# A change to a kernel

A Trainium2 kernel in raw Bass. Each change is traced through the code before it is run; then its result is given, and at the end why.

## The inputs

From the reference program:

~~~python
kernel_name = 'mk_seq_preln_d4_jaxref_r8_e7dad8'
~~~

The reference program's inputs, by name, type and shape:

~~~text
L0_attn_x: float32 [1, 2048, 128]
L0_attn_decay_logit: float32 [128]
L0_attn_W: float32 [128, 128]
L0_attn_b: float32 [128]
L0_attn_conv_w: float32 [128, 1, 5]
L0_attn_conv_b: float32 [128]
L0_ffn_gate_w: float32 [16, 128]
L0_ffn_w1: float32 [16, 128, 64]
L0_ffn_w3: float32 [16, 128, 64]
L0_ffn_w2: float32 [16, 64, 128]
L1_attn_W_qkv: float32 [128, 384]
L1_attn_ln_gamma: float32 [8]
L1_attn_ln_beta: float32 [8]
L1_attn_W_proj: float32 [128, 128]
L1_attn_b_proj: float32 [128]
L1_ffn_gate_w: float32 [16, 128]
L1_ffn_w_gate: float32 [16, 128, 64]
L1_ffn_w_up: float32 [16, 128, 64]
L1_ffn_w_down: float32 [16, 64, 128]
L1_ffn_ws_gate: float32 [128, 64]
L1_ffn_ws_up: float32 [128, 64]
L1_ffn_ws_down: float32 [64, 128]
L2_attn_W_qkva: float32 [384, 128]
L2_attn_gamma: float32 [128]
L2_ffn_Wg: float32 [128, 8]
L2_ffn_bg: float32 [8]
L2_ffn_W1: float32 [8, 128, 256]
L2_ffn_b1: float32 [8, 256]
L2_ffn_W2: float32 [8, 256, 128]
L2_ffn_b2: float32 [8, 128]
L3_attn_proj_mat: float32 [8, 128]
L3_attn_wq: float32 [128, 128]
L3_attn_bq: float32 [128]
L3_attn_wk: float32 [128, 128]
L3_attn_bk: float32 [128]
L3_attn_wv: float32 [128, 128]
L3_attn_bv: float32 [128]
L3_attn_wo: float32 [128, 128]
L3_attn_bo: float32 [128]
L3_attn_ln1_g: float32 [128]
L3_attn_ln1_b: float32 [128]
L3_attn_w1: float32 [128, 512]
L3_attn_b1: float32 [512]
L3_attn_w2: float32 [512, 128]
L3_attn_b2: float32 [128]
L3_attn_ln2_g: float32 [128]
L3_attn_ln2_b: float32 [128]
L3_ffn_W1: float32 [128, 512]
L3_ffn_b1: float32 [512]
L3_ffn_W2: float32 [512, 128]
L3_ffn_b2: float32 [128]
~~~

## The kernel

This version passes the check below. Parts that the changes do not touch are left out, as marked.

~~~python
from contextlib import ExitStack
import numpy as np
import concourse.bass as bass
from concourse import mybir
F32 = mybir.dt.float32
F32R = mybir.dt.float32r
BF16 = mybir.dt.bfloat16
U32 = mybir.dt.uint32
ALU = mybir.AluOpType
ACT = mybir.ActivationFunctionType
AX = mybir.AxisListType
P = 128
T = 2048
CH = 512
NC = T // CH
# ... lines 16 to 33 left out
RAW = [
    ("ident", 128), ("wt0", 128), ("mean_q", 32), ("mean_k", 32), ("spread_q", 128), ("spread_k", 128), ("wqk1", 256), ("proj", 128), ("iota", 16),
    ("head_of_4", 4), ("head_mask", NH), ("decay", 1), ("convw", TAPS), ("b0", 1), ("convb", 1), ("ln_g1", 1),
    ("ln_b1", 1), ("bproj", 1), ("gamma2", 1), ("bg2", 1), ("b1_2", 16), ("bq4", 4), ("bk4", 4),
# ... lines 38 to 95 left out
for _f in FFNS:
# ... lines 97 to 100 left out
    _f.lag = 5 if _f is FFN2 else 3
ROUTED = {f.norm: f for f in FFNS if f.experts}
def build(nc, x_in, w_split, w_exact, w_raw, out):
    with ExitStack() as ctx:
# ... lines 105 to 181 left out
        def raw(name, a=0, n=None):
            o, w = RAW_AT[name]
            return WR[:, o + a:o + a + (w - a if n is None else n)]
        ident = raw("ident")
# ... lines 186 to 264 left out
        proj_sb = sem("proj_sb")
        ks_high = sem("ks_high")
        ks_ready = sem("ks_ready")
# ... lines 268 to 307 left out
        def front_dve(v, chain, n, c, pos):
# ... lines 309 to 364 left out
            if pos == 5 and n != 3:
                v.wait_ge(logits_tok, r + 1)
                src = Rv
                if n == 5:
                    if c == 0:
                        chain(nc.vector.tensor_copy(bg_row, R[:, CH - 8:CH]))
                    chain(nc.vector.tensor_tensor(re, Rv, bcast(bg_row.unsqueeze(1), [P, TL, E]), ALU.add))
# ... lines 372 to 388 left out
            if pos == 9:
                v.wait_ge(chosen, r + 1)
                chain(nc.vector.tensor_reduce(den[:, :], top[:, :, 0:K], AX.X, ALU.add))
                if n == 3:
                    chain(nc.vector.tensor_scalar(den[:, :], den[:, :], 1e-20, None, ALU.add))
# ... lines 394 to 408 left out
        def front_pool(g, chain, n, c, pos):
            m = count(n, c)
            sbase = m + max(0, m - count(6, 0)) if n <= 6 else m + NC
            if pos == 0 or pos == 1 and n == 6:
# ... lines 413 to 416 left out
                if on_act:
                    nc.gpsimd.tensor_scalar(nm[:, :], mv[:, :, 0], -1.0, 0.0, ALU.mult, ALU.add)
                if n == 4:
                    chain(nc.gpsimd.tensor_scalar(ve[:, :], mv[:, :, 1], float(P), 1e-24 * EPS, ALU.mult, ALU.max))
                else:
                    chain(nc.gpsimd.tensor_scalar(ve[:, :], mv[:, :, 1], 1.0, EPS, ALU.mult, ALU.add))
# ... lines 423 to 427 left out
        def front_act(a, chain, n, c, pos):
            m = count(n, c)
            on_act = (n, c) in ON_ACT
            if pos == 1 and on_act:
                a.wait_ge(rstd_ready, m + 1)
                a.wait_ge(norm_turned, m)
                for j in range(TL):
                    i = nc.scalar.activation(XN[:, j, :], X[:, c * TL + j, :], ACT.Identity, scale=rs[:, j:j + 1],
                                             bias=nb[:, j:j + 1])
                i.then_inc(xn_ready_act, 1)
            if pos == 2:
# ... lines 439 to 446 left out
                elif n in (6, 7):
                    g_, b_ = ("g1_3", "e1_3") if n == 6 else ("g2_3", "e2_3")
                    nc.scalar.activation(X32[:, :], norm_bank(n, c)[:, :], ACT.Identity, scale=raw(g_), bias=raw(b_))\
# ... lines 450 to 486 left out
        def first_rstd(g, chain, c):
            g.wait_ge(stats_ready, c + 1)
            w = slice(c * TL, c * TL + TL)
            chain(nc.gpsimd.tensor_scalar(ve0[:, w], mv0[:, w, 1], 1.0, EPS, ALU.mult, ALU.add))
            if c >= NORM_ON_ACT:
                nc.gpsimd.tensor_scalar(nm0[:, w], mv0[:, w, 0], -1.0, 0.0, ALU.mult, ALU.add)
# ... lines 493 to 513 left out
        def first_normalise_act(a, c):
            a.wait_ge(rstd_ready, c + 1)
            for j in range(c * TL, c * TL + TL):
                i = nc.scalar.activation(Z[:, j, :], X[:, j, :], ACT.Identity, scale=rs0[:, j:j + 1],
                                         bias=nb0[:, j:j + 1])
# ... lines 519 to 523 left out
        def first_scan(v, c):
# ... lines 525 to 527 left out
            nc.vector.tensor_tensor_scan(S0[:, c * CH:(c + 1) * CH], bcast(a_dec, [P, CH]), XF0[c],
                                         0.0 if c == 0 else S0[:, c * CH - 1:c * CH], ALU.mult, ALU.add).then_inc(ema_ready, 1)
# ... lines 530 to 543 left out
        def taps_act(a, chain):
            for k in range(TAPS):
                nc.scalar.activation(MADE[:, P * (1 + k):P * (2 + k)], ident, ACT.Copy, scale=raw("convw", k, 1))
            chain(nc.scalar.activation(MADE[:, 0:P], raw("wt0"), ACT.Copy, scale=one_minus_a))
# ... lines 548 to 554 left out
        def centre_weights(v, chain):
            w3 = raw("wqk1").rearrange("p (g d) -> p g d", d=HD)
            made = buf[8][:, 0:2 * P]
            chain(nc.vector.tensor_reduce(wmean[:, :], w3, AX.X, ALU.add))
# ... lines 559 to 567 left out
        def head_weights(g, chain):
            for row, dst in (("ln_g1", key_g), ("ln_b1", key_b)):
                i = nc.gpsimd.tensor_scalar(dst, raw("head_of_4"), raw(row), 1.0, ALU.mult, ALU.mult)
            chain(i)
        def phase_products(g, chain):
            for j in range(4):
                i = nc.gpsimd.tensor_scalar(WM32[:, j * P:(j + 1) * P], raw("proj"), raw("head_of_4", j, 1),
                                            1.0 / (float(np.sqrt(HD)) * 2.0 * float(np.pi)), ALU.mult, ALU.mult)
            chain(i)
        def phase_parts(g, chain, k):
            wm = WM[:, :, :].rearrange("p j m -> p (j m)")
            rows = slice(32 + 64 * k, 64 + 64 * k)
            if k == 0:
                chain(nc.gpsimd.tensor_scalar(wm, WM32, 1.0, 0.0, ALU.mult, ALU.add))
# ... lines 582 to 589 left out
        def negated_weights(g, chain):
# ... lines 591 to 594 left out
            nc.gpsimd.tensor_scalar(WMN[:, :], WM[:, :, :].rearrange("p j m -> p (j m)").bitcast(F32), -1.0, 0.0,
                                    ALU.mult, ALU.add).then_inc(phase_weights, 1)
# ... lines 597 to 603 left out
        def front_pe(pe, n, c, pos):
            m = count(n, c)
            if pos == 2:
# ... lines 607 to 614 left out
                elif norm_bank(n, c) is R:
# ... lines 616 to 669 left out
        def tail_dve(v, chain, t, c):
# ... lines 671 to 673 left out
            if t == 6:
                nc.vector.tensor_tensor(tiles(Z, c), tiles(Z, c), Yv, ALU.add).then_inc(res_done, 1)
            elif t == 7:
                chain(nc.vector.tensor_tensor(tiles(Z, c), tiles(Z, c), Yv, ALU.add))
                nc.vector.tensor_tensor(tiles(X, c), tiles(X, c), tiles(Z, c), ALU.add).then_inc(res_done, 1)
            else:
                nc.vector.tensor_tensor(tiles(X, c), tiles(X, c), Yv, ALU.add).then_inc(res_done, 1)
# ... lines 681 to 696 left out
        def deep_of(f):
            return f is FFN2
# ... lines 699 to 731 left out
        def hooks(f, c, b, hook, tail_late):
            if late_start(f, c, b) and f is FFN2:
# ... lines 734 to 759 left out
        def ffn_activate(a, f, c, b):
# ... lines 761 to 766 left out
            else:
                if in_stage(f, c, b, 4):
                    a.wait_ge(h_ready, n - 3)
                nc.scalar.activation(act_out(f, n), G[n % 2][:, :], ACT.Relu, bias=raw("b1_2", b, 1))\
                    .then_inc(act_done, 1)
        def taken_early(f, c, b):
            return f is FFN1 and c == 0 and b < 2
        def ffn_pe(pe, f, c, hook):
            if c == 0 and f is FFN1:
                pe.wait_ge(o_copied, NU)
            elif c == 0:
                if f is FFN2:
# ... lines 779 to 818 left out
            for b in range(f.blocks):
                if not late_start(f, c, b - 1) and not taken_early(f, c, b):
                    up(c, b)
                if late_start(f, c, b):
                    up(c, 1)
                    if f is FFN0:
# ... lines 825 to 828 left out
                for at_ in lagged(f, c, b, f.lag):
                    down(*at_)
                    if f is FFN0 and at_ == (NC - 1, f.blocks - 3):
                        attn_scores(pe, 0)
                    if f is FFN1 and at_ == (NC - 1, f.blocks - 3):
                        scan_pe(pe, 0)
                    if f is FFN2 and at_ == (NC - 1, f.blocks - 4):
# ... lines 836 to 839 left out
        def ffn_act(a, chain, f, c, hook):
            if c == 0:
                if f is FFN2:
                    a.wait_ge(yt_ready, count(4, 0))
                elif f is FFN0:
# ... lines 845 to 856 left out
            def result(c):
                yt_free(a, f.tail, c)
                a.wait_ge(down_done, block_no(f, c, f.blocks - 1) + 1)
                nc.scalar.activation(YT[:, :], sum_bank(f, c), ACT.Identity, bias=zero).then_inc(yt_ready, 1)
# ... lines 861 to 871 left out
            if c == NC - 1:
                if f is FFN0:
                    nc.scalar.activation(early_tables[:, 0:1], zero, ACT.Exp)
                if f is FFN1:
                    scan_act(a, 0)
                if f is FFN2:
                    nc.scalar.activation(junk[:, 0:1], zero, ACT.Sin)
                result(c)
        def ffn_dve(v, chain, f, c, hook):
            if c == 0 and f is FFN1:
# ... lines 882 to 906 left out
            for b in range(f.blocks):
                if f is FFN0 and (c, b) == (0, 1):
# ... lines 909 to 918 left out
                if (c, b) == (NC - 1, f.blocks - 1):
                    for k in (2, 1):
                        low(nc.vector, v, f, block_no(f, c, f.blocks - k))
                    if f is FFN2:
                        lin_abs(v, 0)
                hooks(f, c, b, hook, 1)
        def low(e_, eng, f, n):
            eng.wait_ge(hh_ready, n + 1)
            if e_ is nc.vector and n:
# ... lines 928 to 932 left out
        def ffn_pool(g, chain, f, c, hook, work):
            for b in range(f.blocks):
                part = LATER_AT.get((c, b), -1) if f is FFN0 else -1
# ... lines 936 to 943 left out
                if f is FFN2 and (c, b) == (0, 6):
# ... lines 945 to 949 left out
                if f is FFN0 and (c, b) == (NC - 1, 5):
# ... lines 951 to 968 left out
        def stage0_act(a, chain, c, hook):
# ... lines 970 to 973 left out
            nc.scalar.activation(YT[:, :], (Y, SP)[c % 2][:, :], ACT.Identity, bias=bias0).then_inc(yt_ready, 1)
# ... lines 975 to 1009 left out
        WK = sb("WK", [P, 3, CH])
# ... lines 1011 to 1042 left out
        def attn_prepare_pe(pe, c, step):
# ... lines 1044 to 1058 left out
            if step == 2:
                pe.wait_ge(centred, 2 * c + 2)
                for j in range(TL):
                    for sq, name, at_ in ((sqq, "mean_q", 0), (sqk, "mean_k", NH)):
                        i = nc.tensor.matmul(R[:, j * GR + at_:j * GR + at_ + NH], sq[:, j * P:(j + 1) * P],
                                             raw(name, at_, NH), start=True, stop=True)
# ... lines 1065 to 1089 left out
        def attn_prepare_act(a, c, step):
# ... lines 1091 to 1099 left out
            if step == 2:
                a.wait_ge(var_full, c + 1)
                nc.scalar.activation(sdev, R[:, 0:TL * GR], ACT.Sqrt, bias=epsv).then_inc(var_read, 1)
# ... lines 1103 to 1128 left out
        def attn_prepare_dve(v, c, step):
# ... lines 1130 to 1137 left out
            if step == 5:
# ... lines 1139 to 1141 left out
                nc.vector.tensor_scalar(QN[c % 2], qc, raw("ln_g1"), raw("ln_b1"), ALU.mult, ALU.add)\
                    .then_inc(qk_ready, 1)
        def attn_keys(eng, c):
# ... lines 1145 to 1151 left out
            for j in ((0, 1) if eng is nc.scalar else (2, 3)):
                dst = KM[c % 2][:, j, :]
                if eng is nc.scalar:
                    i = eng.activation(dst, kc, ACT.Identity, scale=key_g[:, j:j + 1], bias=key_b[:, j:j + 1])
                else:
                    i = eng.tensor_scalar(dst, kc, key_g[:, j:j + 1], key_b[:, j:j + 1], ALU.mult, ALU.add)
            i.then_inc(keys_act if eng is nc.scalar else keys_pool, 1)
# ... lines 1159 to 1275 left out
        def attn_project_act(a, c):
            yt_free(a, 2, c)
            a.wait_ge(y_full, count_y(2, c) + 1)
            nc.scalar.activation(YT[:, :], Y[:, :], ACT.Identity, bias=raw("bproj")).then_inc(yt_ready, 1)
        def attn_project_pool(g, c):
# ... lines 1281 to 1285 left out
            nc.gpsimd.tensor_scalar(rbuf[0][:, :], A32w, 1.0, 0.0, ALU.mult, ALU.add).then_inc(ah_ready, 1)
# ... lines 1287 to 1420 left out
        def scan_dve(v, chain, c):
            v.wait_ge(sig_ready, c + 1)
            v.wait_ge(scan_in, 3 * c + 2)
            chain(nc.vector.tensor_tensor_scan(HS[c % 2], SIG[c % 2], SB[c % 2][1][:, :],
                                               0.0 if c == 0 else HS[(c - 1) % 2][:, CH - 1:CH], ALU.mult, ALU.add))
# ... lines 1426 to 1452 left out
            scan_act(a, 3)
            nc.scalar.activation(junk[:, 1:2], zero, ACT.Exp)
            front_act(a, None, 5, 0, 6)
        def gated_dve(v, chain):
            front_dve(v, chain, 4, 2, 0)
            scan_dve(v, chain, 0)
            scan_out(v, 0)
            tail_dve(v, chain, 3, 3)
            front_dve(v, chain, 4, 3, 0)
            tail_dve(v, chain, 4, 0)
            scan_dve(v, chain, 1)
            front_dve(v, chain, 4, 2, 3)
            scan_out(v, 1)
            front_dve(v, chain, 5, 0, 0)
            scan_dve(v, chain, 2)
            tail_dve(v, chain, 4, 1)
            front_dve(v, chain, 4, 3, 3)
            scan_out(v, 2)
            front_dve(v, chain, 5, 1, 0)
            front_dve(v, chain, 5, 0, 3)
            scan_dve(v, chain, 3)
            front_dve(v, chain, 5, 0, 5)
            tail_dve(v, chain, 4, 2)
            scan_out(v, 3)
            for pos in (7, 8, 9):
                front_dve(v, chain, 5, 0, pos)
            front_dve(v, chain, 5, 1, 1)
        def gated_pool(g, chain):
            for n, c in ((4, 2), (4, 3), (5, 0), (5, 1)):
                front_pool(g, chain, n, c, 0)
        UL = 16
        UP = UL // 2
        PALL = 2 * NC * UP
        TB = [GG, UU]
        def PB(cp):
            return Y if cp else R
        TURNED = [Y, TN]
        KVB = [SP, R]
        OB = [SP, R]
        RA = [S0[:, :]] + [B[:, 4 * k_:4 * k_ + 4, :].rearrange("p a b -> p (a b)") for k_ in range(3)]
        RB = [t_[:, 0:2 * CH] for t_ in RA]
        AB = [t_[:, 2 * CH:4 * CH] for t_ in RA]
        SN, CS = RB, AB
        P32 = [WK[:, 0, :], WK[:, 1, :]]
        FH, FL = wh("w1_2", 0, 4 * CH)
        V4 = STG[:, 0:2, :]
        A32 = VT3 = STG[:, 2, :]
        KS = [[t_[:, k:k + CH] for t_ in wh("keys_parts", 0, 2 * CH) for k in (0, CH)],
              [FH[:, k * CH:(k + 1) * CH] for k in range(4)]]
        TURN = 2.0 * float(np.pi)
        VSTEP = 4
        def proj_no(cp, s_):
            return min(cp, NC) * 5 + max(0, cp - NC) * 4 + s_
        def lin_proj_pe(pe, cp, s_):
            c = cp % NC
            xs = (chunk(XH, c, PAD), chunk(XL, c, PAD))
            k = proj_no(cp, s_)
            if s_ == 0:
                pe.wait_ge(xl_ready, count(6, c) + 1)
            if k:
                pe.wait_ge(proj_sb, k)
            else:
                pe.wait_ge(weights_sb, FFN2.router0 + NC)
            if cp and s_ == 0:
                pe.wait_ge(v4_ready, min(cp, NC))
            if cp > NC + 2 and s_ == 0:
                pe.wait_ge(yt_ready, count(6, cp - NC - 3) + 1)
            if s_ == VSTEP:
                mm3(PB(cp)[:, :], wh("wv3"), xs, True, True).then_inc(proj_full, 1)
            else:
                mm3(PB(cp)[:, :], wh("wk3" if cp < NC else "wq3", s_ * P), xs, True, True).then_inc(proj_full, 1)
        def lin_turn_pe(pe, cp):
            k = proj_no(cp, VSTEP)
            pe.wait_ge(proj_sb, k + 1)
            for j in range(TL):
                i = nc.tensor.transpose(PB(cp)[:, j * P:(j + 1) * P], VT3[:, j * P:(j + 1) * P], ident)
            i.then_inc(vt_turned, 1)
        def lin_turn_act(a, cp):
            k = proj_no(cp, VSTEP)
            a.wait_ge(vt_turned, cp + 1)
# ... lines 1533 to 1539 stand in the diff
                if cp >= 1:
                    a.wait_ge(vt_turned, cp)
                nc.scalar.activation(VT3[:, :], PB(cp)[:, :], ACT.Identity, bias=raw("bv")).then_inc(proj_sb, 1)
# ... lines 1543 to 1550 stand in the diff
            g.wait_ge(proj_sb, proj_no(cp, s_) + 1)
            if cp >= 2 and s_ == 0:
                g.wait_ge(t_full, UP * (cp - 1))
            dst, lo = KS[cp % 2][s_], slice(P // 2, P)
            if cp:
                nc.gpsimd.tensor_scalar(dst, P32[s_ % 2], 1.0, 0.0, ALU.mult, ALU.add).then_inc(ks_high, 1)
            else:
                nc.vector.tensor_copy(dst, P32[s_ % 2]).then_inc(ks_high, 1)
            g.wait_ge(ks_high, 4 * cp + s_ + 1)
            e_.tensor_tensor(dst[lo, :], P32[s_ % 2][lo, :], dst[lo, :].bitcast(F32), ALU.subtract)\
                .then_inc(ks_ready, 1)
            g.wait_ge(ks_ready, 4 * cp + s_ + 1)
        def lin_units(p):
            cp, n = p // UP, 2 * (p % UP)
            return [(2 * p + k, n // 4, (n + k) % 4) for k in range(2)]
        def lin_phases(pe, p):
            cp = p // UP
            if p >= PALL:
                return
            pe.wait_ge(ks_ready, 4 * cp + (4 if p % UP else 2))
            if p >= 2:
                pe.wait_ge(sin_ready, p - 1)
            def shift(sign):
                for k in range(2):
                    rows = slice(32 * k, 32 * k + 32)
                    nc.tensor.matmul(TB[p % 2][:, k * CH:(k + 1) * CH], SHIFT[sign][rows, :],
                                     ONES16[rows, :], start=sign == 0, stop=False)
            def phases(w, last):
                for k, (q, i_, g_) in enumerate(lin_units(p)):
                    dst = TB[p % 2][:, k * CH:(k + 1) * CH]
                    if cp < NC:
                        i = nc.tensor.matmul(dst, KS[cp % 2][g_][:, i_ * P:(i_ + 1) * P], w, start=False, stop=last)
                    else:
                        i = nc.tensor.matmul(dst, w[:, i_ * P:(i_ + 1) * P], KS[cp % 2][g_], start=False, stop=last)
                return i
            shift(0)
            phases(WM[:, :, :].rearrange("p j m -> p (j m)"), False)
            shift(1)
            phases(WMN[:, :], True).then_inc(t_full, 1)
        def lin_use_one(pe, p, s_, k):
            cp = p // UP
            q, i_, g_ = lin_units(p)[k]
            src = (CS, SN)[s_][p % 4][:, k * CH:(k + 1) * CH]
            rows = slice(32 * g_, 32 * g_ + 32)
            if cp < NC:
                i = nc.tensor.matmul(KVB[s_][rows, :], V4[:, cp % 2, i_ * P + 32 * g_:i_ * P + 32 * g_ + 32],
                                     src, start=q < 4, stop=q >= NC * UL - 4)
            else:
                i = nc.tensor.matmul(OB[cp % 2][rows, :], KVT[:, s_, i_, rows], src,
                                     start=i_ == 0 and s_ == 0, stop=i_ == 3 and s_ == 1)
            if s_ and k:
                i.then_inc(pair_used, 1)
        def lin_use(pe, p):
            cp, n = p // UP, p % UP
            pe.wait_ge(cos_ready, p + 1)
            if n == 0:
                if cp < NC:
                    pe.wait_ge(v4_ready, cp + 1)
                elif cp == NC:
                    pe.wait_ge(kv_ready, 1)
                elif cp >= NC + 2:
                    pe.wait_ge(oq_read, cp - NC - 1)
            if n:
                pe.wait_ge(sin_ready, p)
            for k in range(2):
                lin_use_one(pe, p, 0, k)
                if n:
                    lin_use_one(pe, p - 1, 1, k)
            if n == UP - 1:
                pe.wait_ge(sin_ready, p + 1)
                for k in range(2):
                    lin_use_one(pe, p, 1, k)
        def lin_abs(v, p):
            v.wait_ge(t_full, p + 1)
            if p >= 4:
                v.wait_ge(pair_used, p - 3)
            nc.vector.tensor_scalar(AB[p % 4].bitcast(U32), TB[p % 2][:, :].bitcast(U32), 0x7fffffff, None,
                                    ALU.bitwise_and).then_inc(ab_ready, 1)
        def lin_cos(a, p):
            nc.scalar.activation(CS[p % 4], AB[p % 4], ACT.Sin, scale=-TURN, bias=half_pi).then_inc(cos_ready, 1)
        def lin_sin(a, p):
            a.wait_ge(ab_ready, p + 1)
            nc.scalar.activation(SN[p % 4], TB[p % 2][:, :], ACT.Sin, scale=-TURN).then_inc(sin_ready, 1)
        def lin_pool(g, cp, hook):
            if cp == 0:
                body_start(g, 6, 0)
                nc.gpsimd.memset(KVT[:, :, :, :].rearrange("p s j m -> p (s j m)"), 0.0).then_inc(kvt_cleared, 1)
            for n in range(UP):
                if n == 1 and cp > NC:
                    project_pool(g, cp - NC - 1)
                if lin_projects(cp + 1, n - 1) is not None:
                    lin_split(nc.gpsimd, g, cp + 1, lin_projects(cp + 1, n - 1))
                lin_hooks(n, hook, 1, {0: (0,), 1: (1,)})
            if cp == 2 * NC - 1:
                project_pool(g, NC - 1)
        def lin_projects(cp, n):
            s_ = n - (1 if cp <= NC else 0)
            return s_ if cp < 2 * NC and 0 <= s_ < (5 if cp < NC else 4) else None
        def lin_early_pe(pe, b):
            if b == 0:
                pe.wait_ge(piece_ready, READY_AT["wo3"])
            if b % 2 == 0 and 2 <= b <= 10:
                lin_proj_pe(pe, 0, b // 2 - 1)
            if b == 12:
                lin_turn_pe(pe, 0)
        def lin_early_act(a, b):
# ... lines 1657 to 1663 stand in the diff
            if b % 2 == 1 and 3 <= b <= 9:
                lin_split(nc.vector, v, 0, (b - 3) // 2)
        def lin_hooks(n, hook, tail_at, steps):
            if n == tail_at:
                hook(-1)
            for pos in steps.get(n, ()):
                hook(pos)
        def lin_pe(pe, cp, hook):
            if cp == 0:
                body_start(pe, 6, 0)
                lin_phases(pe, 1)
            for n in range(UP):
                p = UP * cp + n
                lin_phases(pe, p + 2)
                if lin_projects(cp + 1, n) is not None:
                    lin_proj_pe(pe, cp + 1, lin_projects(cp + 1, n))
                if cp == NC and n == 0:
                    pe.wait_ge(kvf_ready, 1)
                    pe.wait_ge(proj_sb, proj_no(NC, 4))
                    pe.wait_ge(x32_ready, turned["norms"])
                    pe.wait_ge(res_done, turned["tails"])
                    for s_ in range(2):
                        for j in range(4):
                            i = nc.tensor.transpose(TURNED[s_][:, j * P:(j + 1) * P], V4[:, s_, j * P:(j + 1) * P], ident)
                    i.then_inc(kv_turned, 1)
                if n == 7 and cp + 1 < NC:
                    lin_turn_pe(pe, cp + 1)
                if p == PALL - 1:
                    for k in range(2):
                        ring_up(pe, k)
                lin_use(pe, p)
                if n == 4 and cp > NC:
                    project_pe(pe, cp - NC - 1)
                if cp < NC:
                    lin_hooks(n, hook, 1 if cp == 0 else 3, {2: (2,)})
                else:
                    lin_hooks(n, hook, 5, {3: (2,)})
        def lin_act(a, cp, hook):
            if cp == 0:
                body_start(a, 6, 0)
# ... lines 1704 to 1711 stand in the diff
                    for s_ in range(2):
                        i = nc.scalar.activation(V4[:, s_, :], KVB[s_][:, :], ACT.Copy, scale=1.0 / P)
                    i.then_inc(kvf_ready, 1)
                if n == 0 and cp > NC:
                    output_act(a, cp - NC - 1)
                if n == 5 and cp > NC:
                    project_act(a, cp - NC - 1)
                if n == 7 and cp + 1 < NC:
                    lin_turn_act(a, cp + 1)
                lin_hooks(n, hook, 3, {3: (2,)} if cp < NC else {4: (2,)})
            if cp == 2 * NC - 1:
                output_act(a, NC - 1)
        def lin_dve(v, chain, cp, hook):
            if cp == 0:
                body_start(v, 6, 0)
            for n in range(UP):
# ... lines 1728 to 1733 stand in the diff
                    for s_ in range(2):
                        for j in range(4):
                            at_ = lambda ap2: ap2.rearrange("p (g k d) -> p g k d", g=4, d=HD)[:, :, j, :]
                            i = nc.vector.tensor_copy(at_(KVT[:, s_, j, :]), at_(TURNED[s_][:, j * P:(j + 1) * P]))
                    i.then_inc(kv_ready, 1)
                if cp < NC:
                    lin_hooks(n, hook, 2 if cp == 0 else 4, {0: (0,), 1: (1,), 2: (11,), 6: (3,)})
                else:
                    lin_hooks(n, hook, 7, {0: (0,), 2: (1,), 6: (3,)})
        def output_act(a, c):
            a.wait_ge(pair_used, UP * (NC + c + 1))
            if c == 0:
                a.wait_ge(vt_turned, NC)
            else:
                a.wait_ge(ol_ready, c)
            nc.scalar.activation(A32[:, :], OB[c % 2][:, :], ACT.Copy).then_inc(oq_read, 1)
        def project_pe(pe, c):
            y_bank_free(pe, 6, c)
            pe.wait_ge(proj_sb, proj_no(min(NC + 2 + c, 2 * NC - 1), 3) + 1)
            pe.wait_ge(ol_ready, c + 1)
            mm3(Y[:, :], wh("wo3"), (rbuf[0][:, :], rbuf[1][:, :]), True, True).then_inc(y_full, 1)
        def project_act(a, c):
            yt_free(a, 6, c)
            a.wait_ge(y_full, count_y(6, c) + 1)
            nc.scalar.activation(YT[:, :], Y[:, :], ACT.Identity, bias=raw("bo")).then_inc(yt_ready, 1)
        def project_pool(g, c):
            g.wait_ge(oq_read, c + 1)
            if c:
                g.wait_ge(y_full, count_y(6, c))
            nc.gpsimd.tensor_scalar(rbuf[0][:, :], A32[:, :], 1.0, 0.0, ALU.mult, ALU.add).then_inc(oh_ready, 1)
            g.wait_ge(oh_ready, c + 1)
            nc.gpsimd.tensor_tensor(rbuf[1][:, :], A32[:, :], rbuf[0][:, :].bitcast(F32), ALU.subtract)\
                .then_inc(ol_ready, 1)
        DEEP, RB4 = 4, 4
        UPD = [G[0], G[1], U[0], U[1]]
        AOD = [buf[0], buf[1], buf[2], buf[3]]
        HID = [SCT[:, 0:CH], SCT[:, CH:2 * CH], rbuf[2][:, :], rbuf[3][:, :]]
        LOD = [WE[:, 0:CH], WE[:, CH:2 * CH], rbuf[0][:, :], rbuf[1][:, :]]
        YD = [SP, Y]
        SLOTS = 2 * NC
        RING = SLOTS * RB4
        def ring_of(j):
            return (FFN3, FFN4)[j // NC], j % NC
        def ring_front(j):
            return divmod(count(7, 2) + j, NC) if count(7, 2) + j < count(9, 0) else None
        def ring_tail(j):
            return divmod(count(6, NC - 1) + j, NC)
        def ring_low_on_pool(k):
            return k % RB4 == 3 and k // RB4 < SLOTS - 2
        def ring_up(pe, k):
            j, b = divmod(k, RB4)
            f, c = ring_of(j)
            n = FFN3.block0 + k
            if b == 0:
                pe.wait_ge(piece_ready, READY_AT[f.up])
                pe.wait_ge(piece_ready, READY_AT[f.down])
                pe.wait_ge(xl_ready, count(f.norm, c) + 1)
            if k < DEEP:
                pe.wait_ge(sin_ready, PALL - 1 + k // 2)
            else:
                pe.wait_ge(act_done, n - DEEP + 1)
            mm3(UPD[n % DEEP][:, :], wh(f.up, b * P), (chunk(XH, c, PAD), chunk(XL, c, PAD)), True, True)\
                .then_inc(first_full, 1)
        def ring_down(pe, k):
            j, b = divmod(k, RB4)
            f, c = ring_of(j)
            n = FFN3.block0 + k
            if b == 0:
                if j == 0:
                    pe.wait_ge(oq_read, NC - 1)
                else:
                    pe.wait_ge(yt_ready, count(f.tail, c) - (1 if j > 1 else 0))
            pe.wait_ge(hl_ready, n + 1)
            mm3(YD[j % 2][:, :], wh(f.down, b * P), (HID[n % DEEP], LOD[n % DEEP]), b == 0, b == RB4 - 1)\
                .then_inc(down_done, 1)
        def ring_pe(pe, j):
            for b in range(RB4):
                k = RB4 * j + b
                if k >= 2:
                    ring_up(pe, k)
                if k == 3:
                    project_pe(pe, NC - 1)
                if k >= 3:
                    ring_down(pe, k - 3)
            if ring_front(j):
                front_pe(pe, *ring_front(j), 2)
            tail_pe(pe, *ring_tail(j))
            if j == SLOTS - 1:
                for k in range(RING - 3, RING):
                    ring_down(pe, k)
        def ring_act(a, j):
            f, c = ring_of(j)
            def result(j):
# ... lines 1827 to 1829 left out
                nc.scalar.activation(YT[:, :], YD[j % 2][:, :], ACT.Identity,
                                     bias=raw({"ffn3": "b2_3", "ffn4": "fb2"}[f.key])).then_inc(yt_ready, 1)
            for b in range(RB4):
                k = RB4 * j + b
                n = FFN3.block0 + k
                bias = raw({"ffn3": "b1_3", "ffn4": "fb1"}[f.key], b, 1)
# ... lines 1836 to 1838 left out
                nc.scalar.activation(HID[n % DEEP], UPD[n % DEEP][:, :], ACT.Relu, bias=bias).then_inc(hh_ready, 1)
# ... lines 1840 to 1843 left out
                nc.scalar.activation(AOD[n % DEEP], UPD[n % DEEP][:, :], ACT.Relu, bias=bias).then_inc(act_done, 1)
# ... lines 1845 to 1887 left out
        def slots():
# ... lines 1889 to 1891 left out
            for k, (body, t, n, c) in enumerate(bodies):
                tail = tails.pop() if tails else None
                if t is not None:
# ... lines 1895 to 1904 left out
        def walk(which, eng, chain, do_front, do_tail):
            for body, c, tail, norm, route in slots():
# ... lines 1907 to 1914 left out
                def hook(pos):
# ... lines 1916 to 1918 left out
                    elif pos >= EARLY:
                        if body in (FFN0, FFN2):
                            early = (attn_early_pe, attn_early_act, attn_early_dve) if body is FFN0 else \
# ... lines 1922 to 1964 left out
        def _(g):
            chain = Chain(g, pool_chain)
            state = [0]
            def work(limit):
# ... lines 1969 to 1979 left out
                if kind == "exact":
                    nc.gpsimd.tensor_scalar(WE[:, at_:at_ + n], s_, 1.0, 0.0, ALU.mult, ALU.add)\
                        .then_inc(piece_ready, 1)
                else:
                    hi = WH[:, at_:at_ + n]
                    chain(nc.gpsimd.tensor_scalar(hi, s_, 1.0, 0.0, ALU.mult, ALU.add))
# ... lines 1986 to 2018 left out
        def _(a):
            chain = Chain(a, act_chain)
            a.wait_ge(raw_loaded, 16)
            nc.scalar.activation(a_dec, raw("decay"), ACT.Sigmoid).then_inc(decay_ready, 1)
            chain(nc.scalar.activation(one_minus_a, raw("decay"), ACT.Sigmoid, scale=-1.0))
# ... lines 2024 to 2035 left out
        def _(v):
# ... lines 2037 to 2050 left out
            nc.vector.tensor_scalar(gam2, raw("gamma2"), float(np.sqrt(P)), None, ALU.mult)
            nc.vector.tensor_tensor(bias0, raw("b0"), raw("convb"), ALU.add).then_inc(consts_ready, 1)
# ... lines 2053 to 2065 left out
            nc.vector.tensor_scalar(diag, ident[:, 0:8], raw("bg2"), None, ALU.mult).then_inc(diagonal_ready, 1)
# ... lines 2067 to 2076 left out
def kernel(**inputs):
# ... lines 2078 to 2095 left out
    w = {
# ... lines 2097 to 2114 left out
        "bq4": four_times(f["L3_attn_bq"].reshape(1, P)).reshape(4, P).T,
        "bk4": four_times(f["L3_attn_bk"].reshape(1, P)).reshape(4, P).T, "bv": cols(f["L3_attn_bv"]),
# ... lines 2117 to 2148 left out
~~~

## The check

Each version is built for the chip and then run in the instruction-level simulator with its race detector on. The run must end, and the outputs must be finite and agree with the reference within bounds. A version can fail by a data race, a semaphore race, a deadlock, NaN or inf, wrong values, a read of memory that it has not written, or a refusal by the build. The simulator fills memory that was never written with NaN and refuses most reads of bytes that still belong to an earlier tile. The race detector takes semaphore waits and drains, with what follows from them, as order. Queue order serves between TensorE's matmuls and transposes, except in the row-tile case below; on another engine it does not order a compute instruction's write after an earlier compute instruction's read, whatever the distance. It also counts as data races, when nothing orders them, two engines on one PSUM bank and 32-partition quadrant, reads included; two matmuls from different row tiles of one tiling mode into one bank and quadrant; and two Pool instructions in which different Q7 cores both read or both write the same 16 partitions, the cores being counted from each operand's start partition. A wait on an engine's compute instruction covers its earlier compute instructions. Most reads of SBUF or PSUM bytes last written under another tensor's name are refused, padding included.

## Change 1, to the kernel above

~~~diff
--- before.py
+++ after.py
@@ -1533,7 +1533,7 @@
             if cp >= 2:
                 a.wait_ge(pair_used, UP * (cp - 1))
             nc.scalar.activation(V4[:, cp % 2, :], PB(cp)[:, :], ACT.Copy).then_inc(v4_ready, 1)
-        def lin_proj_act(a, cp, s_):
+        def lin_project(a, cp, s_):
             k = proj_no(cp, s_)
             a.wait_ge(proj_full, k + 1)
             if s_ == VSTEP:
@@ -1543,8 +1543,11 @@
                 return
             if 4 * cp + s_ >= 2:
                 a.wait_ge(ks_ready, 4 * cp + s_ - 1)
-            nc.scalar.activation(P32[s_ % 2], PB(cp)[:, :], ACT.Identity,
-                                 bias=raw("bk4" if cp < NC else "bq4", s_, 1)).then_inc(proj_sb, 1)
+            bias = raw("bk4" if cp < NC else "bq4", s_, 1)
+            if cp == 0:
+                nc.scalar.activation(P32[s_ % 2], PB(cp)[:, :], ACT.Identity, bias=bias).then_inc(proj_sb, 1)
+            else:
+                nc.vector.tensor_scalar(P32[s_ % 2], PB(cp)[:, :], bias, None, ALU.add).then_inc(proj_sb, 1)
         def lin_split(e_, g, cp, s_):
             if s_ == VSTEP:
                 return
@@ -1657,7 +1660,7 @@
             if b == 2:
                 a.wait_ge(piece_ready, len(PIECES))
             if b % 2 == 0 and 2 <= b <= 10:
-                lin_proj_act(a, 0, b // 2 - 1)
+                lin_project(a, 0, b // 2 - 1)
             if b == 12:
                 lin_turn_act(a, 0)
         def lin_early_dve(v, b):
@@ -1704,8 +1707,8 @@
             for n in range(UP):
                 p = UP * cp + n
                 lin_sin(a, p)
-                if lin_projects(cp + 1, n) is not None:
-                    lin_proj_act(a, cp + 1, lin_projects(cp + 1, n))
+                if lin_projects(cp + 1, n) == VSTEP:
+                    lin_project(a, cp + 1, VSTEP)
                 lin_cos(a, p)
                 if cp == NC and n == 0:
                     a.wait_ge(pair_used, NC * UP)
@@ -1728,6 +1731,8 @@
                 p = UP * cp + n
                 if p:
                     lin_abs(v, p)
+                if lin_projects(cp + 1, n) not in (None, VSTEP):
+                    lin_project(v, cp + 1, lin_projects(cp + 1, n))
                 if cp == NC and n == 2:
                     v.wait_ge(kv_turned, 1)
                     v.wait_ge(kvt_cleared, 1)
~~~

### Trace

1. The diff, hunk by hunk.
   - Hunk 1 renames `lin_proj_act` to `lin_project`.
   - Hunk 2 leaves the `P32[s_ % 2]` evacuation on ScalarE for cp == 0. For cp >= 1 it becomes a VectorE `tensor_scalar` from `PB(cp)` with a [P,1] bias, still incrementing `proj_sb`.
   - Hunk 3 is the renamed early call.
   - Hunk 4 makes `lin_act` keep only the VSTEP call.
   - Hunk 5 adds `lin_project(v, cp + 1, s_)` to `lin_dve`, after `lin_abs(v, p)` and before the `kv_turned` block.
   - Touched: PSUM bank Y (`PB(cp)` for cp >= 1), P32, `proj_full`, `proj_sb`, `ks_ready`.

2. Is the new operand set legal? `nc.vector.tensor_scalar(P32[s_ % 2], PB(cp)[:, :], bias, None, ALU.add)` reads one PSUM tensor and one SBUF pointer scalar, and it writes SBUF. The Trainium skill's PSUM page allows VectorE one tensor input from PSUM. Identity plus bias equals add, so the values agree. `bias` comes from "bk4"/"bq4", the same names as before.

3. Can two engines incrementing `proj_sb` confuse a wait?
   - With NC=4, `proj_no` gives k=0..4 for cp 0, 5..9 for cp 1, 10..14 for cp 2, 15..19 for cp 3, 20..23 for cp 4 and 24..27 for cp 5.
   - TensorE's projection k does `pe.wait_ge(proj_sb, k)`, and evacuation k does `a.wait_ge(proj_full, k + 1)`.
   - Increment k+1 therefore follows increment k through TensorE, whichever engine makes them. At the handover k=8 (VectorE) to k=9 (ScalarE), matmul 9 waits for `proj_sb` >= 9. The chain holds.

4. Is P32 overwritten before its readers finish?
   - The new VectorE write for (1,0) waits `ks_ready` >= 3. That covers the split of index 2, which read P32[0].
   - For (5,0) it waits for 19, the split of index 18 (cp 4, s_ 2), again P32[0].
   - Each split waits on `ks_high` before its subtract, so both reads are covered. Pool's read follows `g.wait_ge(proj_sb, proj_no(cp, s_) + 1)`. P32 is ordered.

5. Who rewrites bank Y after the VectorE reads?
   - Within one cp, matmul k+1 waits `proj_sb` >= k+1, which covers read k.
   - `project_pe` for c=0 waits `proj_no(6, 3) + 1` = 32, which covers all cp 6 reads.
   - The remaining writer is the kv transpose block, since `TURNED = [Y, TN]`.

6. TensorE at cp=4, n=0 (p=32), in order:
   - `lin_phases(34)`.
   - `lin_projects(5, 0)`: s_ = 0 - 0 = 0, so `lin_proj_pe(5, 0)` runs as k=24. It waits `proj_sb` >= 24, writes Y and takes `proj_full` to 25.
   - The block then waits `kvf_ready` >= 1, `proj_sb` >= `proj_no(NC, 4)` = 20+0+4 = 24, `x32_ready` and `res_done`, and transposes into Y.
   - The evacuation of k=24 takes `proj_sb` to 25, so the wait for 24 does not cover it.

7. What ordered that read before the change? ScalarE at cp=4, n=0 ran sin(32), the evacuation (5,0), cos(32), then the V4 copies with `then_inc(kvf_ready, 1)`. A wait on that increment covered the earlier ScalarE read of Y. Now the read sits on VectorE, after `lin_abs(v, 32)`, and `kvf_ready` no longer says anything about it.

8. Does another path cover it?
   - sin(32) waits `ab_ready` >= 33, which is `lin_abs(32)`. That is issued before the new read, so it does not include it.
   - `pair_used` >= 32 comes from TensorE's own earlier work.
   - The values in `turned` are set in lines left out. At cp=4, however, VectorE's tail hook is at n=7 and ScalarE's norm hook at n=4. Both lie beyond work that itself needs TensorE past n=0, so those waits can only name earlier instructions.
   - Nothing orders the VectorE read of Y (k=24) before the TensorE transposes into Y. It is a write after read on the same bytes, and the same bank on all four quadrants. The PSUM page says TensorE writing while VectorE reads one bank and quadrant collides, with no arbitration.

9. What does the longer VectorE queue do around `kv_ready`?
   - TensorE ends n=0 with `lin_use(pe, 32)`: n == 0 and cp == NC, so `pe.wait_ge(kv_ready, 1)`.
   - VectorE issues `kv_ready` under `cp == NC and n == 2`. Before that, at n=1, it now runs `lin_project(v, 5, 1)`: k=25, waiting `proj_full` >= 26.
   - Matmul k=25 is issued by TensorE at n=1, after `lin_use(32)`. `proj_full` stands at 25.
   - VectorE waits for TensorE at n=1, and TensorE waits for VectorE at n=2. This is a cycle on every schedule. Before the change the wait for 26 was on ScalarE, and VectorE went on to the copies.

10. Which is met first?
    - The transposes of step 6 come before `lin_use(32)` on TensorE. Their waits can all be met: ScalarE needs only sin(32), cos(32) and `pair_used` 32 to reach `kvf_ready`. They execute before the queues stop.
    - VectorE's read needs only `proj_full` 25 and `ks_ready` 19, so it executes too. Both unordered accesses take place, and only then does the machine stall.

11. Earlier trips, briefly. At cp=0, n=1, VectorE's (1,0) waits `proj_full` >= 6, issued by TensorE at n=1 after `lin_use(0)`, which does not need VectorE's later work. At cp=3, n=1..4 the same holds for k=20..23. VSTEP at n=5 stays on ScalarE. Nothing fails before cp=4.

12. Weighing: two faults stand. One is the unordered VectorE read of Y against the transposes. It is unordered by semaphores on any schedule, and both accesses execute. The other is the certain cycle between `proj_full` 26 and `kv_ready`, just behind it in program order. The race is expected to be reported first; the hang is the close alternative if the detector speaks only after the run ends.

Verdict before the run: it fails with a data race (chance of passing: 2 in 100).

### Result

The version failed with a data race.

~~~text
PsumBankConflict: PSUM bank conflict (core 0): DVE READ(y_bank) and the earlier PE WRITE(y_bank) both use PSUM bank 5, partitions 0-31, and nothing orders them: the earlier instruction is PE instruction #2848 and engine DVE is only synchronized with PE instructions through #2844.
Prior Instruction I-9754 :  PE Matmult out=[dt.float32@y_bank_set+384:[[512, 128], [1, 128]]] in=[dt.float32@WR_set:[[1049, 128], [1, 128]], dt.float32@STG_set+384:[[2048, 128], [1, 128]]] start_tensor_calc=True stop_tensor_calc=True is_transpose=True tile_size=(128, 128) tile_position=(0, 0) 
Current Instruction I-5269 : DVE TensorScalarPtr wait:S[ks_ready]>=19 out=[dt.float32@WK_set:[[1536, 128], [1, 512]]] in=[dt.float32@y_bank_set:[[512, 128], [1, 512]], dt.float32@WR_set+1025:[[1049, 128], [1, 1]]] op0=AluOpType.add reverse0=False op1=AluOpType.bypass reverse1=False apply_transpose=False is_tensor_scalar_addr=False is_scalar_tensor_tensor=False is_tensor_tensor_scan=False negate_second_output=False  update:S[proj_sb]++1
~~~

## Trying a fix

Step 6 already finds the race: the wait for 24 lets the transposes (`PE instruction #2848`, into `y_bank`, bank 5) run beside `DVE TensorScalarPtr wait:S[ks_ready]>=19`, projection 24. The transposes must wait for `proj_sb` 25. Step 9's cycle also needs the `kv_ready` copies ahead of VectorE's evacuation (5, 1).

~~~diff
--- before.py
+++ after.py
@@ -1683,5 +1683,5 @@
                 if cp == NC and n == 0:
                     pe.wait_ge(kvf_ready, 1)
-                    pe.wait_ge(proj_sb, proj_no(NC, 4))
+                    pe.wait_ge(proj_sb, proj_no(NC + 1, 0) + 1)
                     pe.wait_ge(x32_ready, turned["norms"])
                     pe.wait_ge(res_done, turned["tails"])
@@ -1732,7 +1732,5 @@
                 if p:
                     lin_abs(v, p)
-                if lin_projects(cp + 1, n) not in (None, VSTEP):
-                    lin_project(v, cp + 1, lin_projects(cp + 1, n))
-                if cp == NC and n == 2:
+                if cp == NC and n == 1:
                     v.wait_ge(kv_turned, 1)
                     v.wait_ge(kvt_cleared, 1)
@@ -1742,4 +1740,6 @@
                             i = nc.vector.tensor_copy(at_(KVT[:, s_, j, :]), at_(TURNED[s_][:, j * P:(j + 1) * P]))
                     i.then_inc(kv_ready, 1)
+                if lin_projects(cp + 1, n) not in (None, VSTEP):
+                    lin_project(v, cp + 1, lin_projects(cp + 1, n))
                 if cp < NC:
                     lin_hooks(n, hook, 2 if cp == 0 else 4, {0: (0,), 1: (1,), 2: (11,), 6: (3,)})
~~~

`proj_no(NC + 1, 0) + 1` is 25, so the VectorE read of Y ends before the transposes. VectorE reaches that read at n=0 without needing them. At n=1 the copies give `kv_ready` before the wait for `proj_full` 26, and matmul 25 follows `kv_ready`, so it cannot overwrite Y early. No VectorE hook is crossed. The remaining risk is an order in left-out lines that rested on ScalarE making `proj_sb`; it looks smaller than the case for passing. Chance of passing: 77 in 100.

The patched version passed the check.

The pass confirms that the two order changes together suffice in the check; it was not run on a chip. The wait for 25 cures the race. No run tested either order change alone, and the hang was never seen. The evacuation of (5, 0) stays on VectorE, but the transposes can no longer overlap it, and `lin_abs(v, 34)` now queues behind the copies.

## Why change 1 failed

The deciding rule comes from the check: a wait on an engine's compute instruction covers that engine's earlier compute instructions. In the passing kernel the evacuation of (5, 0) stood on ScalarE before the V4 copies, so `pe.wait_ge(kvf_ready, 1)` covered it; a wait on ScalarE's semaphore does not by itself cover a VectorE read.

A chip can be harmed: the PSUM page says TensorE and VectorE on one bank and quadrant at once collide unarbitrated, and where the transposes land first the projections are lost even without overlap. No chip run was made.

The trace in hindsight. Steps 6 to 8 decided it. Step 5 is false in "The remaining writer is the kv transpose block": `lin_turn_pe` also writes Y for cp 1 to 3, after `proj_sb` >= k + 1, and `project_pe` for c 1 to 3 and `ring_down` through `YD` write it later, after all the projections. Step 8's "It is a write after read" holds for the intended order; in the run the write came first. Step 8 reasoned past the left-out values of `turned`; the message settles that they give no order. Step 9's cycle recounts correctly. Its hang was not run, and the patched version does not have it.

To carry over. When a PSUM evacuation moves to another engine, list every later writer of that bank and check which wait covered the old read; a semaphore of the old engine no longer does by itself. Then recheck the new engine's queue for a wait placed ahead of an increment that TensorE needs before it can issue the matmul being waited for.
